# A change to a kernel

A Trainium2 kernel in Tile for eight cores. Each change is traced through the code before it is run; then its result is given, and at the end why.

## The inputs

From the reference program:

~~~python
kernel_name = 'mk_seq_preln_d1_jaxref_r8_c0f5d7'
_drawn_inputs = setup_float32
def setup_float32(seed: int=0):
    np.random.seed(seed)
    _w = jnp.asarray
    def _L0_attn_setup():
        import jax, jax.numpy as jnp
        import numpy as np
        EPS = 1e-08
        def log_g(x):
            return jnp.where(x >= 0, jnp.log(jax.nn.relu(x) + 0.5 + EPS), -jax.nn.softplus(-x) + EPS)
        key = jax.random.key(0)
        k_x, k_w = jax.random.split(key)
        B, S, D, H = (8, 512, 128, 128)
        x_t = jax.random.normal(k_x, (B, S, D), dtype=jnp.float32)
        std = np.sqrt(2.0 / (5.0 * (3 * H)))
        W = jax.random.normal(k_w, (3 * H, D), dtype=jnp.float32) * std
        return {'x_t': x_t, 'W': W}
    _L0_attn_in = _L0_attn_setup()
    def _L0_ffn_setup():
        import jax, jax.numpy as jnp
        import numpy as np
        B, S, D, E, F = (2, 256, 128, 8, 512)
        key = jax.random.key(0)
        k1, k2, k3, k4 = jax.random.split(key, 4)
        x = jax.random.normal(k1, (B, S, D), dtype=jnp.float32)
        gate_w = jax.random.normal(k2, (E, D), dtype=jnp.float32) * 0.02
        w1 = jax.random.normal(k3, (E, D, F), dtype=jnp.float32) * 0.02
        w2 = jax.random.normal(k4, (E, F, D), dtype=jnp.float32) * 0.02
        return {'x': x, 'gate_w': gate_w, 'w1': w1, 'w2': w2}
    _L0_ffn_in = _L0_ffn_setup()
    _d = {'L0_attn_x_t': _L0_attn_in['x_t'], 'L0_attn_W': _L0_attn_in['W'], 'L0_ffn_gate_w': _L0_ffn_in['gate_w'], 'L0_ffn_w1': _L0_ffn_in['w1'], 'L0_ffn_w2': _L0_ffn_in['w2']}
    _x0 = _d['L0_attn_x_t']
    _d['L0_attn_x_t'] = jax.random.normal(jax.random.fold_in(jax.random.key(0), 1), (16, 256, 128), dtype=_x0.dtype)
    del _x0
    return _d
def setup_float32(seed=0):
    import zlib
    import numpy as np
    out = dict(_drawn_inputs(seed))
    spreads = {}
    factors = {}
    for name, (base, spread) in spreads.items():
        noise = np.random.default_rng([zlib.crc32(name.encode()), seed]).standard_normal(out[name].shape)
        drawn = base * np.exp(spread * noise) if base else spread * noise
        out[name] = jnp.asarray(drawn.astype(out[name].dtype))
    for name, factor in factors.items():
        out[name] = (out[name] * factor).astype(out[name].dtype)
    return out
def setup_inputs():
    return {k: jnp.asarray(v).astype(jnp.bfloat16) for k, v in setup_float32(0).items()}
~~~

## The kernel

This version passes the check below.

~~~python
import concourse.bass as bass
from concourse import mybir
from concourse.libnrt import PhysicalAddress
from concourse.replica_groups import get_dma_mask_from_physical, logical_to_physical_core_id
AF = mybir.ActivationFunctionType
OP = mybir.AluOpType
AX = mybir.AxisListType
BF = mybir.dt.bfloat16
F16 = mybir.dt.float16
F32 = mybir.dt.float32
U32 = mybir.dt.uint32
I32 = mybir.dt.int32
ET = mybir.EngineType
B, S, D, E, F = 16, 256, 128, 8, 512
T = 4
C = 64
NS = E * C
NX = D + E + 1
LN_EPS = 1e-05
EPS = 1e-08
def mask_to_root(arm, r):
    base = arm.logical - arm.logical % 8
    node = arm.node_id_4
    return get_dma_mask_from_physical(logical_to_physical_core_id(base + r, node), logical_to_physical_core_id(base, node))
def input_shard_spec():
    return {"L0_attn_x_t": (("core_a", "core_b", "hbm"), None, None)}
def kernel(tc, ins, outs):
    nc = tc.nc
    out = outs[0]
    x_in = ins["L0_attn_x_t"]
    w_in = ins["L0_attn_W"]
    gw_in = ins["L0_ffn_gate_w"]
    w1_in = ins["L0_ffn_w1"]
    w2_in = ins["L0_ffn_w2"]
    with (
        tc.sbuf_pool(name="const", bufs=1) as cp,
        tc.sbuf_pool(name="work", bufs=8) as wp,
        tc.tile_pool(name="psa", bufs=3, space=bass.MemoryType.PSUM) as psa,
        tc.tile_pool(name="psb", bufs=2, space=bass.MemoryType.PSUM) as psb,
        tc.tile_pool(name="psr", bufs=1, space=bass.MemoryType.PSUM) as psr,
        tc.tile_pool(name="psx", bufs=2, space=bass.MemoryType.PSUM) as psx,
    ):
        x = cp.tile([128, 2, 2, D], BF, name="x")
        w = cp.tile([128, 3, D], BF, name="w")
        gw = cp.tile([E, D], BF, name="gw")
        xv = x_in[:, :, :].rearrange("b (p j) d -> b p j d", j=2)
        nc.sync.dma_start(out=x[:, 0], in_=xv[0])
        nc.scalar.dma_start(out=x[:, 1], in_=xv[1])
        nc.sync.dma_start(out=w[:], in_=w_in[:, :].rearrange("(c p) d -> p c d", p=128))
        nc.scalar.dma_start(out=gw[:], in_=gw_in[:, :])
        w1 = cp.tile([128, E, F], BF, name="w1")
        w2 = cp.tile([128, E, 4, D], BF, name="w2")
        for e in range(0, E, 4):
            nc.sync.dma_start(out=w1[:, e : e + 4], in_=w1_in[e : e + 4, :, :].rearrange("e d f -> d e f"))
            nc.sync.dma_start(out=w2[:, e : e + 4], in_=w2_in[e : e + 4, :, :].rearrange("e (p c) d -> p e c d", c=4))
        eps = cp.tile([128, 1], F32, name="eps")
        mhalf = cp.tile([128, 2], F32, name="mhalf")
        onesb = cp.tile([128, 128], BF, name="onesb")
        many = cp.tile([128, 128], BF, name="many")
        ident = cp.tile([128, 128], BF, name="ident")
        identh = cp.tile([128, 128], F16, name="identh")
        aug = cp.tile([128, 2, NX], F32, name="aug")
        tri = cp.tile([128, 128], BF, name="tri")
        iota8 = cp.tile([128, 2, E], F32, name="iota8")
        base = cp.tile([1, 2, E], BF, name="base")
        iotas = cp.tile([128, NS], F16, name="iotas")
        iotap = cp.tile([128, 4], F32, name="iotap")
        every = [cp.tile([128, 8, 2, D], BF, name=f"every{b}") for b in range(2)]
        nc.vector.memset(onesb[:], 1.0)
        nc.vector.memset(eps[:], LN_EPS)
        nc.vector.memset(many[:], 128.0)
        nc.vector.memset(mhalf[:], -0.5)
        for i in range(2):
            nc.vector.memset(aug[:, i, D + E : NX], (-1.0 if i == 0 else 1.0) / D)
        nc.gpsimd.affine_select(out=ident[:], in_=onesb[:], compare_op=OP.is_equal, fill=0.0, base=0,
                                pattern=[[-1, 128]], channel_multiplier=1)
        nc.gpsimd.affine_select(out=tri[:], in_=onesb[:], compare_op=OP.is_gt, fill=0.0, base=0,
                                pattern=[[1, 128]], channel_multiplier=-1)
        nc.gpsimd.iota(iota8[:], pattern=[[0, 2], [1, E]], base=0, channel_multiplier=0, allow_small_or_imprecise_dtypes=True)
        nc.gpsimd.iota(base[:], pattern=[[0, 2], [C, E]], base=0, channel_multiplier=0, allow_small_or_imprecise_dtypes=True)
        nc.gpsimd.iota(iotas[:], pattern=[[1, NS]], base=0, channel_multiplier=0, allow_small_or_imprecise_dtypes=True)
        nc.gpsimd.iota(iotap[:], pattern=[[2 * C, 4]], base=0, channel_multiplier=1, allow_small_or_imprecise_dtypes=True)
        for b in range(2):
            nc.gpsimd.memset(every[b][:].bitcast(F32), 0.0)
        nc.gpsimd.tensor_copy(aug[:, 0, 0:D], ident[:])
        nc.gpsimd.tensor_copy(identh[:], ident[:])
        wT = cp.tile([128, 3, 128], BF, name="wT")
        st = cp.tile([128, 4, 6], F32, name="st")
        mv = cp.tile([128, 4, 2], F32, name="mv")
        sd = cp.tile([128, 4], F32, name="sd")
        rs = cp.tile([128, 4], F32, name="rs")
        xn = cp.tile([128, 4, D], BF, name="xn")
        xnT = [cp.tile([128, S], BF, name=f"xnT{b}") for b in range(2)]
        sp = [cp.tile([128, 2, S], F32, name=f"sp{b}") for b in range(2)]
        dd = [cp.tile([128, S], F32, name=f"d{b}") for b in range(2)]
        gsum = cp.tile([E, 1], F32, name="gsum")
        gm = cp.tile([E, 1], F32, name="gm")
        gwc = cp.tile([E, D], F32, name="gwc")
        xr = cp.tile([128, 4, 128], F32, name="xr")
        fg = [cp.tile([128, S], F32, name=f"fg{b}") for b in range(2)]
        sh = [cp.tile([128, S], F32, name=f"sh{b}") for b in range(2)]
        gg = [cp.tile([128, S], F32, name=f"gg{b}") for b in range(2)]
        v = [cp.tile([128, S], F32, name=f"v{b}") for b in range(2)]
        hT = [cp.tile([128, S], F32, name=f"hT{b}") for b in range(2)]
        res = [cp.tile([128, 2, D], BF, name=f"res{b}") for b in range(2)]
        m8 = [cp.tile([128, 2, 8], F32, name=f"m8{b}") for b in range(2)]
        i8 = [cp.tile([128, 2, 8], U32, name=f"i8{b}") for b in range(2)]
        mask = [cp.tile([128, 2, E], BF, name=f"mask{b}") for b in range(2)]
        tie = [cp.tile([128, 2], BF, name=f"tie{b}") for b in range(2)]
        prod = [cp.tile([128, 2, E], F32, name=f"prod{b}") for b in range(2)]
        slot = [cp.tile([128, 2], F32, name=f"slot{b}") for b in range(2)]
        slot16 = [cp.tile([128, 2], F16, name=f"slot16{b}") for b in range(2)]
        lg = [cp.tile([128, 2, E + 1], F32, name=f"lg{b}") for b in range(2)]
        sq = cp.tile([128, D], BF, name="sq")
        ss = [cp.tile([128, 2], F32, name=f"ss{b}") for b in range(2)]
        vs = [cp.tile([128, 2], F32, name=f"vs{b}") for b in range(2)]
        rs2 = [cp.tile([128, 2], F32, name=f"rs2{b}") for b in range(2)]
        xc = [cp.tile([128, 2, D], BF, name=f"xc{b}") for b in range(2)]
        P = [cp.tile([128, 2, NS], BF, name=f"P{b}") for b in range(2)]
        xs = [[cp.tile([128, NS // n], BF, name=f"xs{b}{i}") for i in range(n)] for b, n in ((0, 2), (1, 2))]
        srow = [cp.tile([128, S], F16, name=f"srow{b}") for b in range(2)]
        PT = [[cp.tile([128, S], BF, name=f"PT{b}{q}") for q in range(4)] for b in range(2)]
        most = cp.tile([1, 1], I32, name="most")
        warm = cp.tile([128, 1], F32, name="warm")
        def stats(b):
            for j in range(2):
                nc.vector.bn_stats(st[:, 2 * b + j], x[:, b, j])
        def spread(b):
            for j in range(2):
                nc.vector.bn_aggr(mv[:, 2 * b + j], st[:, 2 * b + j])
            bs = slice(2 * b, 2 * b + 2)
            nc.scalar.activation(sd[:, bs], mv[:, bs, 1], AF.Sqrt, bias=eps[:])
        def inverse(b):
            bs = slice(2 * b, 2 * b + 2)
            nc.vector.reciprocal(rs[:, bs], sd[:, bs])
        def normed(b, j, eng, pn):
            t = 2 * b + j
            eng.tensor_scalar(xn[:, t], x[:, b, j], mv[:, t, 0:1], rs[:, t : t + 1], op0=OP.subtract, op1=OP.mult)
            nc.tensor.transpose(pn[:, j], xn[:, t], ident[:])
        def gates(b, pn):
            nc.vector.tensor_copy(xnT[b][:].rearrange("d (p j) -> d j p", j=2), pn[:])
            g = psa.tile([128, 2, S], F32, tag="pa", name="gfi")
            for c in range(2):
                nc.tensor.matmul(g[:, c], lhsT=wT[:, c], rhs=xnT[b][:], start=True, stop=True)
            nc.scalar.activation(sp[b][:], g[:], AF.Softplus, scale=-1.0)
        def drive(b, gh):
            nc.vector.scalar_tensor_tensor(gg[b][:], gh[b][:], 0.5 + EPS, sh[b][:], op0=OP.add, op1=OP.max)
        def weigh(b, eng):
            eng.scalar_tensor_tensor(v[b][:], fg[b][:], 1.0, gg[b][:], op0=OP.subtract, op1=OP.mult)
        def scan(b):
            nc.vector.tensor_tensor_scan(hT[b][:], fg[b][:], v[b][:], 0.0, op0=OP.mult, op1=OP.add)
        def add_state(b):
            for j in range(2):
                hj = hT[b][:].rearrange("d (p j) -> d j p", j=2)[:, j]
                nc.tensor.matmul(x1[b][:, j], lhsT=hj, rhs=aug[:, 1], start=False, stop=j == 1)
        def logits(b):
            nc.vector.tensor_copy(lg[b][:], x1[b][:, :, D:NX])
        def peak(b):
            for j in range(2):
                nc.vector.max(m8[b][:, j], lg[b][:, j, 0:E])
        def squares(b, j):
            nc.scalar.activation(sq[:], x1[b][:, j, 0:D], AF.Square, bias=lg[b][:, j, E : E + 1], accum_out=ss[b][:, j : j + 1])
        def variance(b, js, eng):
            eng.tensor_scalar(vs[b][:, js], ss[b][:, js], 1.0 / D, LN_EPS, op0=OP.mult, op1=OP.add)
        def rstd(b, js):
            nc.gpsimd.tensor_tensor(rs2[b][:, js], vs[b][:, js], mhalf[:, js], op=OP.pow)
        def onehot(b):
            nc.vector.tensor_tensor(mask[b][:], lg[b][:, :, 0:E], m8[b][:, :, 0:1].to_broadcast([128, 2, E]), op=OP.is_equal)
        def ties(b):
            nc.vector.tensor_tensor(tie[b][:], m8[b][:, :, 0], m8[b][:, :, 1], op=OP.is_equal)
        t = {}
        def first(b):
            pool, tag = ((psr, "pr"), (psb, "pb"))[b]
            rk = t["rk", b] = pool.tile([128, 4, E], F32, tag=tag, name="rk")
            nc.tensor.matmul(rk[:, 0:2], lhsT=onesb[0:1, :], rhs=base[:], start=True, stop=False)
        def rank(b):
            rk = t["rk", b]
            nc.tensor.matmul(rk[:, 0:2], lhsT=tri[:], rhs=mask[b][:], start=False, stop=False)
            nc.tensor.matmul(rk[:, 1], lhsT=onesb[:], rhs=mask[b][:, 0], start=False, stop=b == 0)
            if b == 1:
                for i in range(2):
                    for j in range(2):
                        nc.tensor.matmul(rk[:, 2 + i], lhsT=onesb[:], rhs=mask[i][:, j], start=False, stop=False)
                for i in range(2):
                    nc.tensor.matmul(rk[:, 2 + i, 0:2], lhsT=many[:], rhs=tie[i][:], start=False, stop=i == 1)
        def centre(b):
            for j in range(2):
                nc.scalar.activation(xc[b][:, j], x1[b][:, j, 0:D], AF.Identity, bias=lg[b][:, j, E : E + 1])
        def pick(b):
            nc.vector.tensor_tensor(prod[b][:], mask[b][:], t["rk", b][:, 0:2], op=OP.mult)
        def place(b):
            nc.vector.tensor_reduce(slot[b][:], prod[b][:], axis=AX.X, op=OP.add)
        def place16(b):
            nc.vector.tensor_copy(slot16[b][:], slot[b][:])
        def spread_slots(b):
            psl = t["psl", b] = psr.tile([128, 2, 128], F32, tag="pr", name="psl")
            for j in range(2):
                nc.tensor.matmul(psl[:, j], lhsT=slot16[b][:, j : j + 1].to_broadcast([128, 128]), rhs=identh[:], start=True, stop=True)
        def slotrow(b, eng):
            if eng is nc.scalar:
                eng.copy(srow[b][:], t["psl", b][:].rearrange("p t q -> p (t q)"))
            else:
                eng.tensor_copy(srow[b][:], t["psl", b][:].rearrange("p t q -> p (t q)"))
        def sortmat(b, j):
            nc.vector.tensor_scalar(P[b][:, j], iotas[:], slot[b][:, j : j + 1], rs2[b][:, j : j + 1], op0=OP.is_equal, op1=OP.mult)
        def gather(b, j):
            if j == 0:
                if b == 0:
                    t["xs", b] = [psa.tile([128, NS // 2], F32, tag="pa", name="pxs")[:] for _ in range(2)]
                else:
                    pxs = psb.tile([128, NS], F32, tag="pb", name="pxs")
                    t["xs", b] = [pxs[:, i * 256 : (i + 1) * 256] for i in range(2)]
                    t["xs", b, "all"] = pxs
            if b == 0:
                for i in range(2):
                    nc.tensor.matmul(t["xs", b][i], lhsT=xc[b][:, j], rhs=P[b][:, j, i * 256 : (i + 1) * 256], start=j == 0, stop=j == 1)
            else:
                nc.tensor.matmul(t["xs", b, "all"][:], lhsT=xc[b][:, j], rhs=P[b][:, j], start=j == 0, stop=j == 1)
        def sorted_rows(b, i, eng):
            if eng is nc.scalar:
                eng.copy(xs[b][i][:], t["xs", b][i])
            else:
                eng.tensor_copy(xs[b][i][:], t["xs", b][i])
        def unsortmat(b, q):
            nc.vector.tensor_scalar(PT[b][q][:], srow[b][:], iotap[:, q : q + 1], None, op0=OP.is_equal)
        def up(b, q):
            h = t["h", b, q] = psa.tile([128, 2, 4, C], F32, tag="pa", name="h")
            for k in range(2):
                e = 2 * q + k
                n = E // len(xs[b])
                for c in range(4):
                    nc.tensor.matmul(h[:, k, c], lhsT=w1[:, e, c::4], rhs=xs[b][e // n][:, (e % n) * C : (e % n + 1) * C],
                                     start=True, stop=True)
        def act(b, q):
            g = t["g", b, q] = wp.tile([128, 2, 4, C], BF, name="g")
            nc.scalar.activation(g[:], t["h", b, q][:], AF.Gelu)
        def down(b, q):
            pool, tag = ((psb, "pb"), (psb, "pb"), (psr, "pr"), (psb, "pb"))[q]
            o = t["o", b, q] = pool.tile([128, D], F32, tag=tag, name="o")
            for c in range(4):
                for k in range(2):
                    nc.tensor.matmul(o[k * C : (k + 1) * C], lhsT=t["g", b, q][:, k, c], rhs=w2[:, 2 * q + k, c], start=c == 0, stop=c == 3)
        def outb(b, q):
            ob = t["ob", b, q] = wp.tile([128, D], BF, name="ob")
            nc.vector.tensor_copy(ob[:], t["o", b, q][:])
        def back(b, q):
            for j in range(2):
                nc.tensor.matmul(x1[b][:, j, 0:D], lhsT=PT[b][q][:, j * 128 : (j + 1) * 128], rhs=t["ob", b, q][:],
                                 start=False, stop=q == 3 and j == 1, skip_group_check=True)
        def result(b, eng):
            if eng is nc.scalar:
                eng.copy(res[b][:], x1[b][:, :, 0:D])
            else:
                eng.tensor_copy(res[b][:], x1[b][:, :, 0:D])
        def largest():
            nc.vector.tensor_reduce(most[:], t["rk", 1][0:1, 2:4].rearrange("p b e -> p (b e)"), axis=AX.X, op=OP.max)
        def every_expert():
            xa = cp.tile([128, 4, D], BF, name="xa")
            xaT = cp.tile([128, 4, 128], BF, name="xaT")
            mf = cp.tile([128, 4, E], F32, name="mf")
            acc = cp.tile([128, 4, D], F32, name="acc")
            for b in range(2):
                for j in range(2):
                    u = 2 * b + j
                    nc.tensor.matmul(x1[b][:, j], lhsT=xr[:, u], rhs=aug[:, 0], start=j == 0, stop=False)
                add_state(b)
                nc.vector.tensor_copy(acc[:, 2 * b : 2 * b + 2], x1[b][:, :, 0:D])
                for j in range(2):
                    nc.vector.max_index(i8[b][:, j], m8[b][:, j], lg[b][:, j, 0:E])
                nc.vector.tensor_tensor(mf[:, 2 * b : 2 * b + 2], iota8[:], i8[b][:, :, 0:1].to_broadcast([128, 2, E]), op=OP.is_equal)
                for j in range(2):
                    u = 2 * b + j
                    nc.vector.tensor_scalar(xa[:, u], xc[b][:, j], rs2[b][:, j : j + 1], None, op0=OP.mult)
                    pa = psb.tile([128, 128], BF, tag="pb", name="pa")
                    nc.tensor.transpose(pa[:], xa[:, u], ident[:])
                    nc.vector.tensor_copy(xaT[:, u], pa[:])
            for e in range(E):
                ga = wp.tile([128, 4, 4, 128], BF, name="ga")
                for c in range(4):
                    ha = psa.tile([128, 4, 128], F32, tag="pa", name="ha")
                    nc.tensor.matmul(ha[:], lhsT=w1[:, e, c::4], rhs=xaT[:], start=True, stop=True)
                    nc.scalar.activation(ga[:, c], ha[:], AF.Gelu)
                for u in range(4):
                    oa = psb.tile([128, D], F32, tag="pb", name="oa")
                    for c in range(4):
                        nc.tensor.matmul(oa[:], lhsT=ga[:, c, u], rhs=w2[:, e, c], start=c == 0, stop=c == 3)
                    nc.vector.scalar_tensor_tensor(acc[:, u], oa[:], mf[:, u, e : e + 1], acc[:, u], op0=OP.mult, op1=OP.add)
            for b in range(2):
                nc.gpsimd.tensor_copy(res[b][:], acc[:, 2 * b : 2 * b + 2])
        def busy(n, pool=psa, tag="pa"):
            pb = pool.tile([128, 512], F32, tag=tag, name="busy")
            for _ in range(n):
                nc.tensor.matmul(pb[:], lhsT=ident[:], rhs=x[:].rearrange("p b j d -> p (b j d)"), start=True, stop=True)
        with tc.manual_schedule(engines={ET.PE, ET.Activation, ET.DVE}):
            pxr = psx.tile([128, 4, 128], BF, tag="px", name="pxr")
            for b in range(2):
                for j in range(2):
                    nc.tensor.transpose(pxr[:, 2 * b + j], x[:, b, j], ident[:])
            pw = psr.tile([128, 3, 128], BF, tag="pr", name="pw")
            for c in range(3):
                nc.tensor.transpose(pw[:, c], w[:, c], ident[:])
            pn = [psb.tile([128, 2, 128], BF, tag="pb", name="pn") for b in range(2)]
            stats(0)
            spread(0)
            stats(1)
            nc.scalar.copy(xr[:], pxr[:])
            inverse(0)
            spread(1)
            nc.scalar.copy(wT[:], pw[:])
            normed(0, 0, nc.vector, pn[0])
            normed(0, 1, nc.vector, pn[0])
            inverse(1)
            normed(1, 0, nc.vector, pn[1])
            normed(1, 1, nc.vector, pn[1])
            gates(0, pn[0])
            gates(1, pn[1])
            nc.vector.tensor_reduce(gsum[:], gw[:], axis=AX.X, op=OP.add)
            nc.vector.tensor_scalar(gm[:], gsum[:], 1.0 / D, None, op0=OP.mult)
            nc.vector.tensor_scalar(gwc[:], gw[:], gm[:], None, op0=OP.subtract)
            gh = [psb.tile([128, S], F32, tag="pb", name="gh") for b in range(2)]
            for b in range(2):
                nc.tensor.matmul(gh[b][:], lhsT=wT[:, 2], rhs=xnT[b][:], start=True, stop=True)
            pg = psr.tile([128, E], F32, tag="pr", name="pg")
            nc.tensor.transpose(pg[:], gwc[:], aug[0:E, 0, 0:E])
            busy(1)
            nc.vector.tensor_copy(aug[:, 0, D : D + E], pg[:])
            nc.vector.tensor_scalar(aug[:, 1, 0 : D + E], aug[:, 0, 0 : D + E], -1.0, None, op0=OP.mult)
            for b in range(2):
                nc.vector.tensor_tensor(dd[b][:], sp[b][:, 0], sp[b][:, 1], op=OP.subtract)
            x1 = []
            for b in range(2):
                xl = psx.tile([128, 2, NX], F32, tag="px", name="x1")
                for j in range(2):
                    nc.tensor.matmul(xl[:, j], lhsT=xr[:, 2 * b + j], rhs=aug[:, 0], start=j == 0, stop=False)
                x1.append(xl)
            for b in range(2):
                nc.scalar.activation(sh[b][:], gh[b][:], AF.Sigmoid)
                nc.scalar.activation(fg[b][:], dd[b][:], AF.Sigmoid, scale=-1.0)
            nc.scalar.activation(warm[:], eps[:], AF.Gelu)
            drive(0, gh)
            weigh(0, nc.vector)
            scan(0)
            drive(1, gh)
            weigh(1, nc.vector)
            busy(5)
            add_state(0)
            plan = [
                (19.30, logits, 0), (19.50, peak, 0), (19.78, onehot, 0), (19.87, variance, 0, slice(0, 1), nc.vector), (19.95, scan, 1),
                (20.53, ties, 0), (20.55, variance, 0, slice(1, 2), nc.vector), (20.62, pick, 0), (20.80, place, 0), (20.95, sortmat, 0, 0),
                (21.34, logits, 1), (21.43, sortmat, 0, 1), (21.75, peak, 1), (21.95, place16, 0), (22.05, onehot, 1), (22.14, ties, 1),
                (22.25, variance, 1, slice(0, 2), nc.vector), (22.75, pick, 1), (22.95, place, 1), (23.10, sortmat, 1, 0), (23.42, sortmat, 1, 1),
                (23.75, place16, 1), (23.82, largest),
                (24.40, sorted_rows, 1, 0, nc.vector), (24.41, sorted_rows, 1, 1, nc.vector), (24.45, slotrow, 1, nc.vector),
                (24.50, unsortmat, 0, 0), (24.60, unsortmat, 0, 1), (24.70, unsortmat, 0, 2), (24.80, unsortmat, 0, 3),
                (25.40, outb, 0, 0), (25.50, outb, 0, 1), (25.60, outb, 0, 2), (25.65, outb, 0, 3),
                (25.70, unsortmat, 1, 0), (25.71, unsortmat, 1, 1), (25.72, unsortmat, 1, 2), (25.73, unsortmat, 1, 3),
                (27.40, result, 0, nc.vector), (27.80, outb, 1, 0), (28.00, outb, 1, 1), (28.20, outb, 1, 2), (28.40, outb, 1, 3),
                (19.51, squares, 0, 0), (19.85, squares, 0, 1), (20.20, centre, 0), (21.50, squares, 1, 0), (21.85, squares, 1, 1), (22.20, centre, 1),
                (20.00, rstd, 0, slice(0, 1)), (20.60, rstd, 0, slice(1, 2)), (22.35, rstd, 1, slice(0, 2)),
                (22.30, sorted_rows, 0, 0, nc.scalar), (22.35, sorted_rows, 0, 1, nc.scalar), (22.71, slotrow, 0, nc.scalar),
                (23.00, act, 0, 0), (23.50, act, 0, 1), (24.10, act, 0, 2), (24.75, act, 0, 3), (24.95, act, 1, 0),
                (25.20, act, 1, 1), (25.25, act, 1, 2), (26.50, act, 1, 3), (29.50, result, 1, nc.scalar),
                (19.40, first, 0), (19.41, first, 1), (20.08, rank, 0), (20.25, busy, 1), (20.70, add_state, 1), (21.35, gather, 0, 0),
                (21.62, busy, 1), (21.80, gather, 0, 1), (22.10, spread_slots, 0), (22.33, rank, 1), (22.40, busy, 1),
                (22.70, up, 0, 0), (22.95, up, 0, 1), (23.60, gather, 1, 0), (23.70, up, 0, 2), (23.80, gather, 1, 1), (24.20, spread_slots, 1),
                (24.30, up, 0, 3), (24.70, up, 1, 0), (24.90, up, 1, 1), (25.10, up, 1, 2),
                (25.30, down, 0, 0), (25.31, down, 0, 1), (25.55, down, 0, 2), (25.62, down, 0, 3), (26.40, up, 1, 3),
                (26.80, back, 0, 0), (26.90, back, 0, 1), (27.00, back, 0, 2), (27.10, back, 0, 3),
                (27.50, down, 1, 0), (27.60, down, 1, 1), (27.90, down, 1, 2), (28.10, down, 1, 3),
                (28.70, back, 1, 0), (28.80, back, 1, 1), (28.90, back, 1, 2), (29.00, back, 1, 3),
            ]
            for _, stage, *args in sorted(plan, key=lambda p: p[0]):
                stage(*args)
            n = nc.values_load(most[0:1, 0:1], engines=[ET.PE, ET.Activation, ET.DVE, ET.Pool], min_val=0, max_val=S + S * 128)
        with tc.If(n > C, preferred_fallthrough_block=False):
            every_expert()
        with tc.collective(replica_groups=[list(range(8))], shared_outs=[every[0][:], every[1][:]], sems=2) as cc:
            sems = cc.sems
            for arm in tc.SwitchCoreId([ET.Pool], n=256):
                me = arm.logical % 8
                if me == 0:
                    total = 0
                    for r in range(1, 8):
                        total += bin(mask_to_root(arm, r)).count("1")
                    cc.wait_entry_barrier(synchronizes=[every[0][:], every[1][:]])
                    for b in range(2):
                        cc.wait_inc(sems[b], total, acquire=[every[b][:]])
                else:
                    root = PhysicalAddress.from_phys(logical_to_physical_core_id(arm.logical - me, arm.node_id_4), node_id=arm.node_id_4)
                    for b in range(2):
                        cc.remote_dma(every[b][:, me], res[b][:], remote_sem=sems[b], pid=root.pnc, routing_id=root.rid,
                                      dma_engine_mask=mask_to_root(arm, me))
        ov = out[:, :, :].rearrange("(r b) (p j) d -> b p r j d", r=8, j=2)
        for b in range(2):
            eng = nc.sync if b == 0 else nc.scalar
            eng.dma_start(out=ov[b][:, 0], in_=res[b][:])
            eng.dma_start(out=ov[b][:, 1:4], in_=every[b][:, 1:4])
            eng.dma_start(out=ov[b][:, 4:8], in_=every[b][:, 4:8])
~~~

## The check

Each version is built for the chip and then run in the instruction-level simulator with its race detector on. The run must end, and the outputs must be finite and agree with the reference within bounds. A version can fail by a data race, a semaphore race, a deadlock, NaN or inf, wrong values, a read of memory that it has not written, or a refusal by the build. The simulator fills memory that was never written with NaN and refuses most reads of bytes that still belong to an earlier tile. Tile gives a tile its slot at its first write; tiles of one tag take their slots in the order in which the code first writes them, while other ready work may be reordered; a deadlock over slots is found when the kernel is built. The race detector takes semaphore waits and drains, with what follows from them, as order. Queue order serves between TensorE's matmuls and transposes, except in the row-tile case below; on another engine it does not order a compute instruction's write after an earlier compute instruction's read, whatever the distance. It also counts as data races, when nothing orders them, two engines on one PSUM bank and 32-partition quadrant, reads included; two matmuls from different row tiles of one tiling mode into one bank and quadrant; and two Pool instructions in which different Q7 cores both read or both write the same 16 partitions, the cores being counted from each operand's start partition. A wait on an engine's compute instruction covers its earlier compute instructions. Most reads of SBUF or PSUM bytes last written under another tensor's name are refused, padding included.

## Change 1, to the kernel above

~~~diff
--- before.py
+++ after.py
@@ -335,35 +335,37 @@
                 x1.append(xl)
             for b in range(2):
                 nc.scalar.activation(sh[b][:], gh[b][:], AF.Sigmoid)
+            for b in range(2):
                 nc.scalar.activation(fg[b][:], dd[b][:], AF.Sigmoid, scale=-1.0)
             nc.scalar.activation(warm[:], eps[:], AF.Gelu)
             drive(0, gh)
+            drive(1, gh)
             weigh(0, nc.vector)
+            weigh(1, nc.vector)
             scan(0)
-            drive(1, gh)
-            weigh(1, nc.vector)
-            busy(5)
+            scan(1)
+            busy(2)
             add_state(0)
+            add_state(1)
             plan = [
-                (19.30, logits, 0), (19.50, peak, 0), (19.78, onehot, 0), (19.87, variance, 0, slice(0, 1), nc.vector), (19.95, scan, 1),
-                (20.53, ties, 0), (20.55, variance, 0, slice(1, 2), nc.vector), (20.62, pick, 0), (20.80, place, 0), (20.95, sortmat, 0, 0),
-                (21.34, logits, 1), (21.43, sortmat, 0, 1), (21.75, peak, 1), (21.95, place16, 0), (22.05, onehot, 1), (22.14, ties, 1),
-                (22.25, variance, 1, slice(0, 2), nc.vector), (22.75, pick, 1), (22.95, place, 1), (23.10, sortmat, 1, 0), (23.42, sortmat, 1, 1),
-                (23.75, place16, 1), (23.82, largest),
-                (24.40, sorted_rows, 1, 0, nc.vector), (24.41, sorted_rows, 1, 1, nc.vector), (24.45, slotrow, 1, nc.vector),
+                (19.90, logits, 0), (20.12, peak, 0), (20.40, onehot, 0), (20.495, variance, 0, slice(0, 1), nc.vector), (20.57, logits, 1),
+                (20.65, ties, 0), (20.78, peak, 1), (20.93, variance, 0, slice(1, 2), nc.vector), (21.00, pick, 0), (21.09, onehot, 1),
+                (21.22, place, 0), (21.25, ties, 1), (21.50, sortmat, 0, 0), (21.83, sortmat, 0, 1), (22.20, pick, 1), (22.28, place16, 0),
+                (22.41, place, 1), (22.60, sortmat, 1, 0), (22.93, sortmat, 1, 1), (23.25, place16, 1), (23.32, largest),
+                (24.30, sorted_rows, 1, 0, nc.vector), (24.31, sorted_rows, 1, 1, nc.vector), (24.45, slotrow, 1, nc.vector),
                 (24.50, unsortmat, 0, 0), (24.60, unsortmat, 0, 1), (24.70, unsortmat, 0, 2), (24.80, unsortmat, 0, 3),
                 (25.40, outb, 0, 0), (25.50, outb, 0, 1), (25.60, outb, 0, 2), (25.65, outb, 0, 3),
                 (25.70, unsortmat, 1, 0), (25.71, unsortmat, 1, 1), (25.72, unsortmat, 1, 2), (25.73, unsortmat, 1, 3),
                 (27.40, result, 0, nc.vector), (27.80, outb, 1, 0), (28.00, outb, 1, 1), (28.20, outb, 1, 2), (28.40, outb, 1, 3),
-                (19.51, squares, 0, 0), (19.85, squares, 0, 1), (20.20, centre, 0), (21.50, squares, 1, 0), (21.85, squares, 1, 1), (22.20, centre, 1),
-                (20.00, rstd, 0, slice(0, 1)), (20.60, rstd, 0, slice(1, 2)), (22.35, rstd, 1, slice(0, 2)),
-                (22.30, sorted_rows, 0, 0, nc.scalar), (22.35, sorted_rows, 0, 1, nc.scalar), (22.71, slotrow, 0, nc.scalar),
-                (23.00, act, 0, 0), (23.50, act, 0, 1), (24.10, act, 0, 2), (24.75, act, 0, 3), (24.95, act, 1, 0),
+                (20.13, squares, 0, 0), (20.47, squares, 0, 1), (20.82, squares, 1, 0), (21.16, squares, 1, 1), (21.51, centre, 0), (22.00, centre, 1),
+                (20.60, rstd, 0, slice(0, 1)), (21.05, rstd, 0, slice(1, 2)), (21.70, variance, 1, slice(0, 2), nc.gpsimd), (21.80, rstd, 1, slice(0, 2)),
+                (22.70, sorted_rows, 0, 0, nc.scalar), (22.71, sorted_rows, 0, 1, nc.scalar), (23.20, slotrow, 0, nc.scalar),
+                (23.35, act, 0, 0), (23.60, act, 0, 1), (24.10, act, 0, 2), (24.95, act, 0, 3), (25.10, act, 1, 0),
                 (25.20, act, 1, 1), (25.25, act, 1, 2), (26.50, act, 1, 3), (29.50, result, 1, nc.scalar),
-                (19.40, first, 0), (19.41, first, 1), (20.08, rank, 0), (20.25, busy, 1), (20.70, add_state, 1), (21.35, gather, 0, 0),
-                (21.62, busy, 1), (21.80, gather, 0, 1), (22.10, spread_slots, 0), (22.33, rank, 1), (22.40, busy, 1),
-                (22.70, up, 0, 0), (22.95, up, 0, 1), (23.60, gather, 1, 0), (23.70, up, 0, 2), (23.80, gather, 1, 1), (24.20, spread_slots, 1),
-                (24.30, up, 0, 3), (24.70, up, 1, 0), (24.90, up, 1, 1), (25.10, up, 1, 2),
+                (20.35, first, 0), (20.36, first, 1), (20.60, rank, 0), (20.70, busy, 1), (21.29, rank, 1), (21.50, busy, 1),
+                (21.90, gather, 0, 0), (22.30, gather, 0, 1), (22.65, spread_slots, 0), (22.80, busy, 1),
+                (23.10, up, 0, 0), (23.40, up, 0, 1), (23.60, gather, 1, 0), (23.65, gather, 1, 1), (23.90, up, 0, 2), (24.35, spread_slots, 1),
+                (24.40, up, 0, 3), (24.70, up, 1, 0), (24.90, up, 1, 1), (25.15, up, 1, 2),
                 (25.30, down, 0, 0), (25.31, down, 0, 1), (25.55, down, 0, 2), (25.62, down, 0, 3), (26.40, up, 1, 3),
                 (26.80, back, 0, 0), (26.90, back, 0, 1), (27.00, back, 0, 2), (27.10, back, 0, 3),
                 (27.50, down, 1, 0), (27.60, down, 1, 1), (27.90, down, 1, 2), (28.10, down, 1, 3),
~~~

### Trace

1. Hunks in order.
 - The Sigmoid loop is split: sh0, sh1, fg0, fg1 on ACT in place of sh0, fg0, sh1, fg1.
 - DVE order becomes drive 0, drive 1, weigh 0, weigh 1, scan 0, scan 1. The planned `scan, 1` entry is gone.
 - `busy(5)` becomes `busy(2)`, one "pa" tile as before. `add_state(1)` moves from the plan (20.70) to directly after `add_state(0)`.
 - The plan times of the DVE, ACT and PE stages change. `variance` for block 1 moves to `nc.gpsimd`. The busy calls stay three in number, at 20.70, 21.50 and 22.80.
 - Tags touched: "pa" (3 slots), "pb" (2), "pr" (1), "px" (2 banks holding x1). S is 256, so `g` of [128, 2, 256] F32 is 2048 bytes, one bank. The pools total 3+2+1+2 = 8 banks. No shape changes.

2. Front part. `drive(b)` reads gh[b] and sh[b], both written earlier in the code: the gh matmuls, then the first Sigmoid loop. `weigh` reads fg[b] from the second loop and gg[b] from drive; `scan` reads fg[b] and v[b]. Every one of these tiles is per block, so running both drives before a weigh overwrites nothing. `add_state(1)` reads hT[1], written by `scan(1)` two calls earlier. Scan 1 is issued exactly once, since the plan no longer holds it, and add_state 1 likewise outside `every_expert`. No double accumulation arises.

3. Could `logits(1)` wait on something behind it? It is traced at 20.57 and needs add_state 1 on PE, which needs scan 1 on DVE, which lies before logits 0. PE before it holds only `busy(2)` and add_state 0. The wait runs backwards in every queue, so no cycle.

4. Sorted DVE stream: logits0 19.90, peak0 20.12, onehot0 20.40, variance0a 20.495, logits1 20.57, ties0 20.65, peak1 20.78, variance0b 20.93, pick0 21.00, onehot1 21.09, place0 21.22, ties1 21.25, sortmat00 21.50, sortmat01 21.83, pick1 22.20, place16 0 22.28, place1 22.41, sortmat10 22.60, sortmat11 22.93, place16 1 23.25, largest 23.32, sorted_rows 1 24.30 and 24.31, slotrow1 24.45.
 Since dependencies follow trace order, each read must come later than its write.
 - variance0a (20.495) follows squares 0,0 (20.13); variance0b (20.93) follows squares 0,1 (20.47).
 - pick0 (21.00) follows rank 0 (20.60), which follows onehot0 (20.40) and first 0 (20.35).
 - sortmat00 (21.50) follows place0 (21.22) and rstd 0a (20.60); sortmat01 (21.83) follows rstd 0b (21.05).

5. Is `rank(1)` moved ahead of one of its inputs? It reads `mask[0]`, `mask[1]` and both `tie` tiles. It sits at 21.29, and the last of these writes, `ties, 1`, is at 21.25, with onehot1 at 21.09. The margin is 0.04, but the sort key decides exactly, so tie[1] is written before it is read. pick1 (22.20) and largest (23.32) follow.

6. ACT stream: squares 00, 01, 10 (20.82), 11 (21.16), centre0 21.51, centre1 22.00, sorted_rows 0 at 22.70 and 22.71, slotrow0 23.20, act00 23.35, act01 23.60, act02 24.10, act03 24.95, act10 25.10, act11 25.20, act12 25.25, act13 26.50.
 squares 1,0 uses lg[1] as bias, written at 20.57. gather 0,0 (21.90) needs centre0 and sortmat00; gather 0,1 (22.30) needs sortmat01. gather 1 (23.60, 23.65) needs centre1 and sortmat10/11. Each act follows its up: 23.10, 23.40, 23.90, 24.40, 24.70, 24.90, 25.15, 26.40.

7. "pa" first writes: g0, g1, busy, busy(2), busy 20.70, busy 21.50, pxs, pxs, busy 22.80, up00, up01, up02, up03, up10, up11, up12, up13. While the two pxs live, busy 22.80 uses the third slot, whose previous busy tile has no reader. The next three ups need that slot and the two freed by ACT sorted_rows at 22.70 and 22.71, which wait on nothing later than gather 0,1 at 22.30. up03 needs act00, up10 act01, up11 act02, up12 (25.15) act03 (24.95), itself waiting on up03 (24.40). up13 needs act10. Every release precedes its claimant, so this tag holds no cycle.

8. "pr": pw, pg, rk0, psl0, psl1, o02, o12. psl0 (22.65) waits for pick0; psl1 (24.35) waits for slotrow0 on ACT (23.20), which reads psl0. o02 (25.55) waits for slotrow1 (24.45).
 "pb": rk1 takes gh0's place after drive 0, and the gather tile takes gh1's after drive 1. o00 (25.30) needs largest; o01 (25.31) needs sorted_rows 1; o03 (25.62) needs outb 00 (25.40), which waits on unsortmat 0 and o00 only. All point to earlier work.

9. The new Pool instruction: `eng.tensor_scalar(vs[b][:, js], ss[b][:, js], 1.0 / D, LN_EPS, ...)`. vs and ss are SBUF F32 tiles with immediates; the Trainium skill's PSUM page bars GpSimd only from PSUM, so memory placement is legal. All operands start at partition 0 with 128 partitions, so each Q7 core meets its own 16. ss[1] is written by squares at 20.82 and 21.16; the Pool variance is traced at 21.70 and rstd at 21.80. Tile adds the wait on ACT and the one between the two. sortmat10 (22.60) waits on rs2[1].

10. PSUM collisions. The same page says a bank and quadrant may not serve two engines at once, reads included. x1[0] is read by DVE in logits0 and by ACT in squares; squares takes lg[0] as bias, so it waits for logits0. x1[1] is ordered the same way through lg[1]. PE add_state 1 writes x1[1], a different "px" bank from the one logits0 reads. rk0 and rk1 are in different pools. `back` 0 writes x1[0] at 26.80, after centre0; Tile tracks that pair.

11. Accumulation flags. `first` clears its own bank's bits only, and rk's bank has no other open group. x1 keeps start on j == 0 before either add_state, so later adds accumulate. PE completes in issue order, and no new full-array pair brings a second row tile into one bank. Removing three busy matmuls removes no data, since nobody reads `pb`.

12. Weighing: the reordering keeps every producer traced before its consumer, and slot claims always wait on earlier releases. The riskiest new access is rank 1's read of tie[1], closed by `(21.25, ties, 1)` ahead of `(21.29, rank, 1)`; next is the Pool variance, closed by its SBUF operands. The forecast is that the version passes.

Verdict before the run: it passes the check (chance of passing: 93 in 100).

### Result

The version passed the check.

## Why change 1 passed

A near version read memory that it had not written, or went out of bounds:

~~~text
concourse.bass_interp.WorkerFailure: Worker process crashed during simulation: 1 (exit code 1), 2 (exit code 1), 3 (exit code 1), 4 (exit code 1), 5 (exit code 1), 6 (exit code 1), 7 (exit code 1), 8 (exit code 1)
Worker 1 raised RuntimeError: Attempt to read data for sbuf tensor tie1_190 (id: 60) accessed memory that's uninitialized
(The other workers' errors are in this exception's `raised`, and on stderr.)
~~~

From that version to this one:

~~~diff
--- before.py
+++ after.py
@@ -351,5 +351,5 @@
                 (19.90, logits, 0), (20.12, peak, 0), (20.40, onehot, 0), (20.495, variance, 0, slice(0, 1), nc.vector), (20.57, logits, 1),
                 (20.65, ties, 0), (20.78, peak, 1), (20.93, variance, 0, slice(1, 2), nc.vector), (21.00, pick, 0), (21.09, onehot, 1),
-                (21.22, place, 0), (21.35, ties, 1), (21.50, sortmat, 0, 0), (21.83, sortmat, 0, 1), (22.20, pick, 1), (22.28, place16, 0),
+                (21.22, place, 0), (21.25, ties, 1), (21.50, sortmat, 0, 0), (21.83, sortmat, 0, 1), (22.20, pick, 1), (22.28, place16, 0),
                 (22.41, place, 1), (22.60, sortmat, 1, 0), (22.93, sortmat, 1, 1), (23.25, place16, 1), (23.32, largest),
                 (24.30, sorted_rows, 1, 0, nc.vector), (24.31, sorted_rows, 1, 1, nc.vector), (24.45, slotrow, 1, nc.vector),
~~~

Under `manual_schedule` the plan is sorted by time and each stage is called in that order, so a tile must be written at an earlier key than any read. The change pulls `rank, 1` forward from 22.33 to 21.29, and that is where it could most easily have broken. With `b == 1`, `rank` runs `rhs=tie[i][:]` for both blocks, and only `ties(1)` writes `tie[1]`. Here `(21.25, ties, 1)` sorts before `(21.29, rank, 1)`, after `(20.78, peak, 1)` has written `m8[1]`; `onehot, 1` at 21.09 supplies `mask[1]`. Before the change 22.14 preceded 22.33.

The near version differs only in that key, 21.35. PE's read of `tie[1]` was then emitted before any write, so no dependency could make it wait, and the message names `tie1_190` as uninitialized. The deciding rule comes from the code's sort, the stated check on unwritten memory, and that message.

On a chip. No chip run of this version is shown, and a pass in the simulator leaves that open.

The trace in hindsight. Step 5 decided it: it compared 21.25 with 21.29 and named `tie[1]`. Two side claims are too narrow. Step 3: "PE before it holds only `busy(2)` and add_state 0"; PE also holds earlier transposes, the `g`, `gh` and `x1` matmuls and `busy(1)`, none needing later work. Step 8: outb 00 "waits on unsortmat 0 and o00 only"; it also stands behind `sorted_rows, 1` and `slotrow, 1` on DVE, all traced earlier. Step 2 miscounts: "two calls earlier" should be three, since `busy(2)` and `add_state(0)` stand between `scan(1)` and `add_state(1)`. None of the three alters the conclusion. The pass settles the slot-cycle doubts of steps 7 and 8, and for the simulator the Pool `variance` of step 9.

To carry over. When a sorted plan of stages is retimed, list every tile each moved stage reads, including those for another block or inside a conditional, and compare the writer's key with the reader's new key.
